# A change to a kernel

A Trainium2 kernel in raw Bass. Each change is traced through the code before it is run; then its result is given, and at the end why.

## The inputs

From the reference program:

~~~python
kernel_name = 'mk_xattn_seq_d1_seqx_r2_51e4e8'
~~~

The reference program's inputs, by name, type and shape:

~~~text
x: float32 [4, 2048, 640]
ctx_768: float32 [4, 154, 384]
L0_xattn_Wq: float32 [640, 640]
L0_xattn_Wk: float32 [384, 640]
L0_xattn_Wv: float32 [384, 640]
L0_xattn_Wq_ca: float32 [4, 640]
L0_xattn_Wk_ca: float32 [384, 640]
L0_xattn_Wv_ca: float32 [384, 640]
L0_xattn_Wout: float32 [640, 640]
L0_xattn_b_out: float32 [640]
~~~

## The kernel

This version passes the check below. Parts that the changes do not touch are left out, as marked.

~~~python
from contextlib import ExitStack
import numpy as np
import concourse.bass as bass
from concourse import mybir
F32 = mybir.dt.float32
F32R = mybir.dt.float32r
ACT = mybir.ActivationFunctionType
ALU = mybir.AluOpType
AX_X = mybir.AxisListType.X
B, S, HID = 4, 2048, 640
HEADS, DH = 8, 80
CAD, TOK, CTX = 384, 4, 154
KEYS = CTX - TOK
SCALE = float(DH) ** -0.5
P = 128
KT = HID // P
CT = CAD // P
CHUNK = 512
CHUNKS = S // CHUNK
ST = CHUNK // P
NST = S // P
VW = DH + 1
REM = KEYS - P
GRP = 4
HT = HEADS * TOK
HALF = HID // 2
BH = B * HT
ROW_OF = np.linspace(0, CAD - 1, S).astype(np.int64)
WIN0 = [int(ROW_OF[CHUNK * i]) for i in range(CHUNKS)]
WIN = max(int(ROW_OF[CHUNK * i + CHUNK - 1]) - WIN0[i] + 1 for i in range(CHUNKS))
TILE_HEADS = [[h for h in range(HEADS) if h * DH < (j + 1) * P and (h + 1) * DH > j * P] for j in range(KT)]
PAIRS = [(j, h) for j in range(KT) for h in TILE_HEADS[j]]
PAIR_AT = {jh: n for n, jh in enumerate(PAIRS)}
BANK_HEADS = [[0, 1, 2], [3, 4, 5], [6, 7]]
def score_runs():
    runs = []
    for bank, heads in enumerate(BANK_HEADS):
        for j in range(KT):
            own = [h for h in TILE_HEADS[j] if h in heads]
            if own:
                runs.append((bank, j, own[0], len(own)))
    return runs
RUNS = score_runs()
SLOTS = S // P
# ... lines 45 to 59 left out
    used, copied, use, bank = [0, 0], [0, 0], {}, 1
    for name in order:
        bank = name[2] if name[0] == "o" else 1 - bank
        use[name] = (bank, used[bank], copied[bank])
# ... lines 64 to 66 left out
X_EARLY = [[], [0], [2], []]
X_LATE = [[], [1], [3, 4], []]
GATHER_AT = 1
T_USE, T_USED, T_COPIED = turns()
T_HIGH = {}
# ... lines 72 to 74 left out
T_HIGHS = len(T_HIGH)
START = 1
GX = CHUNKS * KT
RUNG = 16
DIFF = TOK - 1
YW = HEADS * DIFF
SW = YW + 1
GYW = YW + TOK
PHASES, GROUPS = 2, 4
UNITS = CHUNKS * CT * GROUPS
M_BANKS = 3
T_BANK = 2
E_BUFS = 3
E_W = GROUPS * CAD
def constants():
# ... lines 90 to 95 left out
    pick = np.zeros((CHUNKS, WIN, CHUNK), np.float32)
    for s in range(S):
        pick[s // CHUNK, ROW_OF[s] - WIN0[s // CHUNK], s % CHUNK] = 1
    rem_of = np.zeros((GRP * REM, GRP), np.float32)
    for p in range(GRP * REM):
        rem_of[p, p // REM] = 1
    last_row = np.zeros((1, 1), np.float32)
    hi_lo = np.eye(2, dtype=np.float32)
    spread = np.zeros((1, 1), np.float32)
# ... lines 105 to 107 left out
    def __init__(self, eng, sem, rounds, per_round):
        self.eng, self.sem, self.base, self.per_round, self.n = eng, sem, rounds * per_round, per_round, 0
    def done(self, instruction):
        instruction.then_inc(self.sem, 1)
        self.n += 1
        self.eng.wait_ge(self.sem, self.base + self.n)
    def close(self):
        assert self.n == self.per_round, (self.n, self.per_round)
def cross_attention(nc, x, ctx, Wq, Wk, Wv, Wq_ca, Wk_ca, Wv_ca, Wout, b_out,
                    c_ident, c_head_of, c_block_of, c_pick, c_rem_of, c_last_row, c_hi_lo, c_spread, out):
    with ExitStack() as stack:
        def sb(name, shape, dt=F32):
            return stack.enter_context(nc.sbuf_tensor(name, shape, dt))
        def sem(name):
            return stack.enter_context(nc.semaphore(name))
        ident = sb("ident", [P, P])
        head_of = sb("head_of", [P, KT, HEADS])
        rem_of = sb("rem_of", [GRP * REM, GRP])
        hi_lo = sb("hi_lo", [P, 2])
        wq_h, wq_l = sb("wq_h", [P, KT, HID], F32R), sb("wq_l", [P, KT, HID], F32R)
        wo_h, wo_l = sb("wo_h", [P, KT, HID], F32R), sb("wo_l", [P, KT, HID], F32R)
        vw2_b = sb("vw2_b", [3 * HT + 2, HID], F32R)
        vw2_all = nc.dram_tensor("vw2_all", (3, B * HT, HID), F32, kind="Internal").ap()
        gyw_b = sb("gyw_b", [P, len(PAIRS), GYW])
        gyw_all = nc.dram_tensor("gyw_all", (B, P, len(PAIRS) * GYW), F32, kind="Internal").ap()
# ... lines 133 to 137 left out
        wv = y_flat[:, CT * HID:2 * CT * HID].rearrange("p (k n) -> p k n", k=CT)
# ... lines 139 to 143 left out
        gst = sb("gst", [P, ST, HEADS, RUNG])
# ... lines 145 to 155 left out
        pick = sb("pick", [WIN, CHUNK])
        p2_rows = sb("p2_rows", [3 * HT + 2, 2, CHUNK], F32R)
        keys_h, keys_l = sb("keys_h", [P, len(PAIRS), KEYS], F32R), sb("keys_l", [P, len(PAIRS), KEYS], F32R)
        v_main = sb("v_main", [P, HEADS, VW])
        v_rem = sb("v_rem", [GRP * REM, 2, GRP, VW])
        v_tail = sb("v_tail", [REM, HID])
        qt_h, qt_l = sb("qt_h", [P, KT, CHUNK], F32R), sb("qt_l", [P, KT, CHUNK], F32R)
        g = qt_l[:, 0:CHUNKS, :].rearrange("p j s -> p (j s)")
        neg_max = sb("neg_max", [P, 2, HEADS])
        o_rec = sb("o_rec", [P, HEADS])
        ot_h, ot_l = sb("ot_h", [P, 2, HID], F32R), sb("ot_l", [P, 2, HID], F32R)
        work = sb("work", [P, E_BUFS * E_W])
        at = 0
        probs = work[:, at:at + HEADS * KEYS].rearrange("p (h k) -> p h k", h=HEADS)
        at += HEADS * KEYS
        probs_rem = work[:, at:at + HEADS * REM].rearrange("p (h k) -> p h k", h=HEADS)
        at += HEADS * REM
        probs_t = work[:, at:at + (HEADS + 2) * P].rearrange("p (h k) -> p h k", h=HEADS + 2)
        at += (HEADS + 2) * P
        o_norm = work[:, at:at + HID]
        at += HID
        o_tile = work[:, at:at + 2 * HID].rearrange("p (k n) -> p k n", k=2)
        assert at + 2 * HID <= E_BUFS * E_W
        e_buf = [work[:, n * E_W:(n + 1) * E_W].rearrange("p (j c) -> p j c", j=GROUPS) for n in range(E_BUFS)]
        xt = work[:, 0:KT * CHUNK].rearrange("p (k s) -> p k s", k=KT)
        enc_t = work[:, KT * CHUNK:KT * CHUNK + CT * KEYS].rearrange("p (c k) -> p c k", c=CT)
        stage_w = xc[:, 0:KT, :]
        wq_t = [xc[:, KT + j, :] for j in range(3)] + [o_norm[:, :], probs_t[:, 5:10, :].rearrange("p a b -> p (a b)")]
        vw2_h, vw2_l = ot_h[:, 0, :], ot_l[:, 0, :]
# ... lines 185 to 188 left out
        k2_bd = probs_t[:, 0:KT, :]
        wqca_in, bias_in, ca_rows = o_tile[0:TOK, 0, :], o_tile[3 * HT:3 * HT + 2, 0, :], o_tile[0:B * TOK, 1, 0:CAD]
        bias_tmp = o_tile[3 * HT:3 * HT + 2, 1, :]
        probs_flat = probs[:, :, :].rearrange("p a b -> p (a b)")
        small_n, kv2_n = CT * B * TOK + KT * TOK, 2 * KT * B * TOK
        small_t = probs_flat[:, 0:small_n]
        ca_t = small_t[:, 0:CT * B * TOK].rearrange("p (k n) -> p k n", k=CT)
        wqca_t = small_t[:, CT * B * TOK:].rearrange("p (k n) -> p k n", k=KT)
        kv2_t = probs_flat[:, small_n:small_n + kv2_n].rearrange("p (a j n) -> p a j n", a=2, j=KT)
        v2_at = small_n + kv2_n
        v2_bd = probs_flat[:, v2_at:v2_at + KT * BH].rearrange("p (k n) -> p k n", k=KT)
        ps_t = stack.enter_context(nc.psum_tensor("ps_t", [P, 2, 512], F32))
        ps_s = stack.enter_context(nc.psum_tensor("ps_s", [P, 3, 512], F32))
        ps_w = stack.enter_context(nc.psum_tensor("ps_w", [P, 3, 512], F32))
# ... lines 203 to 210 left out
        dve_setup, dve_ca, dve_split, dve_max, dve_z, dve_p2, dve_tile = (
            sem("dve_setup"), sem("dve_ca"), sem("dve_split"), sem("dve_max"), sem("dve_z"), sem("dve_p2"),
            sem("dve_tile"))
        kv_in, enc_full, enc_ready, kv_full, keys_ready, vals_ready, v_rem_in = (
            sem("kv_in"), sem("enc_full"), sem("enc_ready"), sem("kv_full"), sem("keys_ready"),
            sem("vals_ready"), sem("v_rem_in"))
        keys_high = sem("keys_high")
        y_ones = sem("y_ones")
        xc_in = [sem("xc_in0"), sem("xc_in1")]
# ... lines 220 to 229 left out
        pick_in, p2c_ready = sem("pick_in"), sem("p2c_ready")
        vw2_out, vw2_in, t_high = sem("vw2_out"), sem("vw2_in"), sem("t_high")
        t_full, t_free = [sem("t_full0"), sem("t_full1")], [sem("t_free0"), sem("t_free1")]
        s_full, nmax_ready, p_ready, rem_ready = sem("s_full"), sem("nmax_ready"), sem("p_ready"), sem("rem_ready")
        ov_full, on_ready, ot_high, ot_low, y_full, ya_ready, y_ready = (
            sem("ov_full"), sem("on_ready"), sem("ot_high"), sem("ot_low"), sem("y_full"),
            sem("ya_ready"), sem("y_ready"))
        stored = [sem("stored0"), sem("stored1")]
        x_rows = x.rearrange("b (c t p) n -> (b c) p t n", t=ST, p=P)
        out_rows = out.rearrange("b (n p) h -> (b n) p h", p=P)
        SETUP_LOADS = 12
        KV_LOADS = 6
        block = stack.enter_context(nc.Block())
        def bank_of(use):
            return T_USE[use][0]
        def filled(b, use):
            return b * T_USED[T_USE[use][0]] + T_USE[use][1] + 1
        def before(b, use):
            return START + b * T_COPIED[T_USE[use][0]] + T_USE[use][2]
        def copied(b, use):
            return before(b, use) + 1
# ... lines 251 to 253 left out
        z_banks = [ps_s[0:WIN, 1, :], ps_s[0:WIN, 0, :]]
        def gy(bank):
            return ps_w[:, bank, 0:2 * HEADS * GYW].rearrange("p (t h n) -> p t h n", t=2, h=HEADS)
        def unit(u):
            phase, v = divmod(u, UNITS)
            q, v = divmod(v, CT * GROUPS)
            ct, r = divmod(v, GROUPS)
            return phase, q, ct, r, ps_s[:, u % M_BANKS, :]
        @block.sync
        def _(sp):
# ... lines 264 to 270 left out
            with sp.Fori(0, B) as b:
# ... lines 272 to 281 left out
                def load_x(i, k):
                    sp.dma_start(xc[:, k * ST:(k + 1) * ST, :],
                                 x_rows[bass.ds(b * CHUNKS + i, 1)].rearrange("a p t n -> p (a t) n")).then_inc(xc_in[k], 16)
# ... lines 285 to 288 left out
                for i in range(2, CHUNKS):
                    sp.wait_ge(gx_turned, b * GX + (i - 1) * KT)
                    load_x(i, i % 2)
                sp.wait_ge(vw2_out, 16 * 3)
                for r in range(3):
                    sp.dma_start(vw2_b[r * HT:(r + 1) * HT, :].bitcast(F32), vw2_all[r, bass.ds(b * HT, HT), :]).then_inc(vw2_in, 16)
                sp.wait_ge(vals_ready, b + 1)
                for q in range(GRP):
                    sp.dma_start(v_rem[q * REM:(q + 1) * REM, :, q, 0:DH],
                                 v_tail[:, :].rearrange("p (r q d) -> p r q d", r=2, q=GRP)[:, :, q, :]).then_inc(v_rem_in, 16)
                for i in range(2):
                    sp.wait_ge(gx_turned, b * GX + (i + 3) * KT)
                    load_x(i, i)
                for c in range(CHUNKS):
                    if c:
                        sp.wait_ge(t_full[bank_of(("gather", c - 1))], filled(b, ("gather", c - 1)))
                    sp.dma_start(pick[:, :], c_pick[c]).then_inc(pick_in, 16)
                    if 1 <= c < CHUNKS - 1:
# ... lines 307 to 309 left out
        def _(pe):
            def mm(out, lhs, rhs, start, stop):
                return nc.tensor.matmul(out, lhs, rhs, start=start, stop=stop, skip_group_check=True)
            def mm3(out, lhs_h, lhs_l, rhs_h, rhs_l, start, stop):
                mm(out, lhs_h, rhs_h, start, False)
                mm(out, lhs_h, rhs_l, False, False)
                return mm(out, lhs_l, rhs_h, False, stop)
            def turned(out, in_):
                k = in_.shape[0]
                return nc.tensor.transpose(out, in_, ident[0:k, 0:k])
            pe.wait_ge(su_wq_in, 16 * 2)
            def turn_wq(dst, j):
                for k in range(KT):
                    last = turned(dst[:, k * P:(k + 1) * P], stage_w[:, k, j * P:(j + 1) * P])
                return last
# ... lines 325 to 356 left out
            def turn_x(k, kt, bank, full):
                for t in range(ST):
                    last = turned(bank[:, t * P:(t + 1) * P], xc[:, k * ST + t, kt * P:(kt + 1) * P])
                last.then_inc(full, 1)
            with pe.Fori(0, B) as b:
                pe.wait_ge(kv_in, 16 * KV_LOADS * (b + 1))
                pe.wait_ge(y_ready, START + b * NST)
                for c in range(CT):
                    turned(ps_t[:, 0, c * KEYS:c * KEYS + P], ctx_in[:, 0, c * P:(c + 1) * P])
                    last = turned(ps_t[:, 0, c * KEYS + P:(c + 1) * KEYS], ctx_in[0:REM, 1, c * P:(c + 1) * P])
                last.then_inc(enc_full, 1)
                pe.wait_ge(enc_ready, b + 1)
                for j in range(KT):
                    for c in range(CT):
                        mm(ps_s[:, j // 3, j % 3 * KEYS:(j % 3 + 1) * KEYS], wk[:, c, j * P:(j + 1) * P],
                           enc_t[:, c, :], c == 0, c == CT - 1)
                for half in range(2):
                    cols = slice(half * HALF, (half + 1) * HALF)
                    tail = (ps_s[0:REM, 2, 0:HALF], ps_t[0:REM, 1, 0:HALF])[half]
                    for c in range(CT):
                        mm(ps_w[:, half, 0:HALF], enc_t[:, c, 0:P], wv[:, c, cols], c == 0, c == CT - 1)
                    for c in range(CT):
                        mm(tail, enc_t[:, c, P:KEYS], wv[:, c, cols], c == 0, c == CT - 1)
                for c in range(CT):
                    last = turned(ps_w[:, 2, c * TOK:(c + 1) * TOK], ca_rows4[:, c * P:(c + 1) * P])
                last.then_inc(kv_full, 1)
                pe.wait_ge(vals_ready, b + 1)
                def turn_base(a):
                    for c in range(CT):
                        last = turned(ps_w[:, a, c * P:(c + 1) * P], cst[:, c, a, :])
                    last.then_inc(ca_base_full, 1)
                def products(i, kt):
                    pe.wait_ge(xt_copied, b * GX + i * KT + kt + 1)
                    if kt == 0 and i == 0:
                        pe.wait_ge(ca_base_ready, PHASES * (b + 1))
                    if kt == 0 and i:
                        pe.wait_ge(y_copied, (b * CHUNKS + i) * 2)
                    h0, hs, n0 = TILE_HEADS[kt][0], len(TILE_HEADS[kt]), PAIR_AT[(kt, TILE_HEADS[kt][0])]
                    for t in range(ST):
                        at = t % 2 * HEADS * GYW + h0 * GYW
                        last = mm(ps_w[:, t // 2, at:at + hs * GYW], xt[:, kt, t * P:(t + 1) * P],
                                  gyw_b[:, n0:n0 + hs, :].rearrange("p n k -> p (n k)"), kt == 0 and t % 2 == 0, kt == KT - 1)
                    last.then_inc(gx_used, 1)
                def turn_g(i):
                    pe.wait_ge(g_split, (b * CHUNKS + i + 1) * 2)
                    if i:
                        pe.wait_ge(g_ready, b * CHUNKS + i)
                    for t in range(ST):
                        last = turned(ps_w[:, 2, t * P:(t + 1) * P], gst[:, t, :, :].rearrange("p h k -> p (h k)"))
                    last.then_inc(gt_full, 1)
# ... lines 407 to 419 left out
                def max_units(first, n):
                    for u in range(first, first + n):
                        max_unit(u)
# ... lines 423 to 446 left out
                def turn_ca(a):
                    pe.wait_ge(cst_max, b * PHASES + a + 1)
                    for c in range(CT):
                        last = turned(ps_s[:, T_BANK, c * P:(c + 1) * P], cst[:, c, a, :])
                    last.then_inc(ca_full, 1)
# ... lines 452 to 464 left out
                def weigh(a, st):
                    n = a * NST + st
                    pe.wait_ge(w_ready, b * PHASES * NST * 2 + n * 2 + 2)
                    if st == 0 and a == 0:
                        pe.wait_ge(y_ones, 2 * (b + 1))
                    if st == 0 and a:
                        pe.wait_ge(ssum_ready, b * PHASES + a)
                    for j in range(GROUPS):
                        last = mm(ps_w[32 * j:32 * (j + 1), 2, 0:CAD], y_all[:, st, 2 * j + a, :], e_buf[n % E_BUFS][:, j, :],
                                  st == 0, st == NST - 1)
                    last.then_inc(w_used, 1)
                def turn_z(a):
                    pe.wait_ge(ssum_ready, b * PHASES + a + 1)
                    for w in range(CHUNKS):
                        last = turned(z_banks[a][:, w * P:(w + 1) * P], ssum[:, WIN0[w]:WIN0[w] + WIN])
                    last.then_inc(z_full, 1)
# ... lines 481 to 493 left out
                    weigh(1, st)
                    if st == 2:
                        turn_z(0)
                pe.wait_ge(v_rem_in, 16 * GRP * (b + 1))
                tile0, chunk0 = b * SLOTS, b * CHUNKS
                def turn_for_q(c, kts):
                    if 0 in kts:
                        pe.wait_ge(xc_in[c % 2], 16 * (b * CHUNKS + 2 + c // 2 + 1))
                    for kt in kts:
                        use = ("x", c, kt)
                        pe.wait_ge(t_free[bank_of(use)], before(b, use))
                        turn_x(c % 2, kt, ps_t[:, bank_of(use), :], t_full[bank_of(use)])
# ... lines 506 to 520 left out
                def gather(c):
                    use = ("gather", c)
                    pe.wait_ge(pick_in, 16 * (chunk0 + c + 1))
                    pe.wait_ge(p2c_ready, chunk0 + c + 1)
                    pe.wait_ge(t_free[bank_of(use)], before(b, use))
                    mm(ps_t[0:3 * HT, bank_of(use), :], p2_chunk[:, :], pick[:, :], True, True).then_inc(t_full[bank_of(use)], 1)
# ... lines 527 to 544 left out
                def turn_weights(s, parts):
                    if parts[0] == 0:
                        if s:
                            pe.wait_ge(ot_low, tile0 + s)
                        pe.wait_ge(p_ready, tile0 + s + 1)
                    else:
                        pe.wait_ge(rem_ready, tile0 + s + 1)
                    for part in parts:
                        use = ("p", s, part)
                        bank = bank_of(use)
                        pe.wait_ge(t_free[bank], before(b, use))
                        if part < 2:
                            for q in range(GRP):
                                last = turned(ps_t[:, bank, q * P:(q + 1) * P], probs[:, GRP * part + q, 0:P])
                        else:
                            for r in range(2):
                                last = turned(ps_t[0:GRP * REM, bank, r * P:(r + 1) * P],
                                              probs_rem[:, GRP * r:GRP * (r + 1), :].rearrange("p q k -> p (q k)"))
                        last.then_inc(t_full[bank], 1)
                def values(s):
                    banks = (2, 0)
                    for r in range(2):
                        use = ("p", s, r)
                        pe.wait_ge(t_free[bank_of(use)], copied(b, use))
                        if r == 1:
                            pe.wait_ge(ya_ready, START + tile0 + s)
                        for q in range(GRP):
                            h = GRP * r + q
                            mm(ps_w[:, banks[r], q * VW:(q + 1) * VW], probs_t[:, h, :], v_main[:, h, :], q == 0, False)
                    use = ("p", s, 2)
                    pe.wait_ge(t_free[bank_of(use)], copied(b, use))
                    for r in range(2):
                        mm(ps_w[:, banks[r], 0:GRP * VW], probs_t[0:GRP * REM, HEADS + r, :],
                           v_rem[:, r, :, :].rearrange("p q v -> p (q v)"), False, True).then_inc(ov_full, 1)
                def turn_o(s):
                    pe.wait_ge(on_ready, tile0 + s + 1)
                    for bank in range(2):
                        pe.wait_ge(t_free[bank], before(b, ("o", s, bank)))
                    for j in range(KT):
                        last = turned(ps_t_flat[:, j * P:(j + 1) * P], o_norm[:, j * P:(j + 1) * P])
                        if j in (3, 4):
                            last.then_inc(t_full[j - 3], 1)
# ... lines 587 to 636 left out
        def _(act):
# ... lines 638 to 651 left out
            for r, part in enumerate((vw2_h, vw2_l, vw2_h)):
                act.dma_start(vw2_all[r], part.bitcast(F32)).then_inc(vw2_out, 16)
            with act.Fori(0, B) as b:
                act.wait_ge(enc_full, b + 1)
                nc.scalar.activation(enc_t[:, :, :].rearrange("p c k -> p (c k)"), ps_t[:, 0, 0:CT * KEYS], copy).then_inc(enc_ready, 1)
                act.wait_ge(kv_full, b + 1)
                for half in range(2):
                    nc.scalar.activation(v_main[:, half * GRP:(half + 1) * GRP, 0:DH],
                                         ps_w[:, half, 0:HALF].rearrange("p (h d) -> p h d", h=GRP), copy)
                    tail = (ps_s[0:REM, 2, 0:HALF], ps_t[0:REM, 1, 0:HALF])[half]
                    last = nc.scalar.activation(v_tail[:, half * HALF:(half + 1) * HALF], tail, copy)
                last.then_inc(vals_ready, 1)
                def copy_x(m):
                    i, kt = divmod(m, KT)
                    act.wait_ge(gx_turned, b * GX + m + 1)
                    if i:
                        act.wait_ge(gx_used, b * GX + m - KT + 1)
                    nc.scalar.activation(xt[:, kt, :], gx_banks[m % 2], copy).then_inc(xt_copied, 1)
                def copy_y(i):
                    for bank in range(2):
                        act.wait_ge(g_split, (b * CHUNKS + i) * 2 + bank + 1)
                        st = i * ST + 2 * bank
                        nc.scalar.activation(y_all[:, st:st + 2, :, 0:YW], gy(bank)[:, :, :, 0:YW], copy).then_inc(y_copied, 1)
                def copy_g(i):
                    act.wait_ge(gt_full, b * CHUNKS + i + 1)
                    nc.scalar.activation(g[:, i * CHUNK:(i + 1) * CHUNK], ps_w[:, 2, :], copy).then_inc(g_ready, 1)
# ... lines 678 to 707 left out
                def high(dst, use):
                    act.wait_ge(t_full[bank_of(use)], filled(b, use))
                    nc.scalar.activation(dst, ps_t[:, bank_of(use), :], copy).then_inc(t_high, 1)
                for kt in range(KT):
                    high(xt_h[:, kt, :], ("x", 0, kt))
                act.wait_ge(s2_ready, START + b + 1)
                nc.scalar.activation(p2[:, :, :], s2[:, :, :], exp, scale=SCALE).then_inc(e2_ready, 1)
                def turned_weights(dst, src, use):
                    act.wait_ge(t_full[bank_of(use)], filled(b, use))
                    nc.scalar.activation(dst, src, copy).then_inc(t_free[bank_of(use)], 1)
                def weights(s):
                    if s:
                        use = ("p", s - 1, 1)
                        act.wait_ge(t_full[bank_of(use)], filled(b, use))
                    act.wait_ge(nmax_ready, tile0 + s + 1)
                    for h in range(HEADS):
                        bank, c = h // 3, h % 3
                        last = nc.scalar.activation(probs[:, h, :], ps_s[:, bank, c * KEYS:(c + 1) * KEYS], exp,
                                                    bias=neg_max[:, s % 2, h:h + 1], scale=SCALE)
                    last.then_inc(p_ready, 1)
                def store(s):
                    act.wait_ge(y_ready, START + tile0 + s + 1)
                    act.dma_start(out_rows[bass.ds(tile0 + s, 1)].rearrange("a p n -> p (a n)"),
                                  o_tile[:, s % 2, :]).then_inc(stored[s % 2], 16)
# ... lines 732 to 734 left out
                for s in range(SLOTS):
                    c, t = divmod(s, ST)
                    if t == ST - 1 and c + 1 < CHUNKS:
                        for j in range(KT):
                            high(qt_h[:, j, :], ("q", c + 1, j))
                    use = ("p", s, 0)
                    turned_weights(probs_t[:, 0:GRP, :], ps_t[:, bank_of(use), :].rearrange("p (r s) -> p r s", r=GRP), use)
                    if s + 1 < SLOTS:
                        weights(s + 1)
                    use = ("p", s, 2)
                    turned_weights(probs_t[0:GRP * REM, HEADS:HEADS + 2, :],
                                   ps_t[0:GRP * REM, bank_of(use), 0:2 * P].rearrange("p (r s) -> p r s", r=2), use)
                    if s > 1:
                        store(s - 2)
                    if c + 1 < CHUNKS:
# ... lines 750 to 759 left out
        def _(pool):
            for b in range(B):
                pool.wait_ge(kv_full, b + 1)
                nc.gpsimd.memset(y_all[:, :, :, YW:SW], 1.0).then_inc(y_ones, 1)
                nc.gpsimd.memset(y_all[:, :, :, SW:SW + 7], 0.0).then_inc(y_ones, 1)
        @block.vector
        def _(dve):
            v = nc.vector
            steps = Steps(dve, dve_setup, 0, 0)
            for started in (s2_ready, y_ready, ya_ready, *t_free, *stored):
                dve.sem_inc(started, START)
            v.memset(p2_rows[3 * HT:3 * HT + 2, :, :].bitcast(F32), 1.0)
            v.memset(v_main[:, :, DH:VW], 1.0)
            v.memset(cst[:, :, :, :], 0.0)
            v.memset(gst[:, :, :, 3 * TOK + 2:RUNG], 0.0)
            v.memset(gst[:, :, :, 3 * TOK:3 * TOK + 2], 1.0)
            steps.done(v.memset(v_rem[:, :, :, :], 0.0))
            dve.wait_ge(su_turned, 1)
            for j, src in enumerate((ps_t_flat, ps_s_flat, ps_w_flat)):
                v.tensor_copy(wq_t[j], src[:, 0:HID])
            n = CT * B * TOK + KT * TOK
            v.tensor_copy(small_t, ps_s[:, 2, 0:n]).then_inc(su_turned_ready, 1)
            dve.wait_ge(su_turned_ready, 1)
            for r in range(2):
                v.tensor_copy(v_rem[:, r, :, DH], rem_of[:, :])
            rows = slice(3 * HT, 3 * HT + 2)
            steps.done(v.tensor_copy(vw2_b[rows, :], bias_in))
            steps.done(v.tensor_tensor(bias_tmp, bias_in, vw2_b[rows, :], ALU.subtract))
# ... lines 788 to 829 left out
            with dve.Fori(0, B) as b:
# ... lines 831 to 843 left out
                def k_psum(j):
                    return ps_s[:, j // 3, j % 3 * KEYS:(j % 3 + 1) * KEYS]
# ... lines 846 to 869 left out
                def unit_maxima(first, n):
                    for u in range(first, first + n):
                        _, q, ct, r, bank = unit(u)
                        dve.wait_ge(max_full, b * PHASES * UNITS + u + 1)
                        n = ct * GROUPS + r
                        v.tensor_reduce(unit_max[:, n, q:q + 1], bank, AX_X, ALU.max).then_inc(max_free, 1)
                maxima = Steps(dve, dve_max, b, 2 * PHASES)
                def place_maxima(a):
                    dve.wait_ge(max_free, b * PHASES * UNITS + (a + 1) * UNITS)
                    maxima.done(v.tensor_reduce(row_max[:, :, :].rearrange("p c r -> p (c r)"), unit_max[:, :, :], AX_X, ALU.max))
                    at = RUNG * a + 3 * TOK
                    high, low = by_rung[:, :, a, :, at], by_rung[:, :, a, :, at + 1]
                    maxima.done(v.tensor_scalar(high.bitcast(F32R), row_max[:, :, :], -1.0, None, ALU.mult))
                    v.scalar_tensor_tensor(low.bitcast(F32R), row_max[:, :, :], -1.0, high, ALU.mult, ALU.subtract).then_inc(cst_max, 1)
                    dve.wait_ge(ca_full, b * PHASES + a + 1)
                    v.tensor_copy(ca_mat[:, a, :], ps_s[:, T_BANK, 0:CAD]).then_inc(ca_ready, 1)
# ... lines 886 to 899 left out
                def head_means(a):
                    dve.wait_ge(z_full, b * PHASES + a + 1)
                    z = z_banks[a].rearrange("p (n k) -> p n k", k=32)
                    zs.done(v.reciprocal(z_rec[:, :], z[:, :, YW]))
                    v.tensor_tensor(z_norm[:, :, :], z[:, :, 0:YW],
                                    z_rec[:, :].unsqueeze(2).broadcast_to([WIN, CHUNKS * GROUPS, YW]), ALU.mult).then_inc(z_done, 1)
                    dve.wait_ge(z_done, b * PHASES + a + 1)
                    zs.done(v.tensor_reduce(s2_diff[:, a, :, :], z_norm[:, :, :].rearrange("p (w j) k -> p w k j", j=GROUPS),
                                            AX_X, ALU.add))
                head_means(0)
                tile0 = b * SLOTS
                def low(dst, high_part, use):
                    dve.wait_ge(t_high, b * T_HIGHS + T_HIGH[use] + 1)
                    v.tensor_tensor(dst, ps_t[:, bank_of(use), :], high_part, ALU.subtract).then_inc(t_free[bank_of(use)], 1)
# ... lines 914 to 936 left out
                def pick_window(c):
                    v.tensor_copy(p2_chunk[:, :], p2_rep[:, c, :, :].rearrange("p r n -> p (r n)")).then_inc(p2c_ready, 1)
                def picked(c):
                    use = ("gather", c)
                    dve.wait_ge(t_full[bank_of(use)], filled(b, use))
                    steps.done(v.tensor_copy(p2_rows[0:3 * HT, c % 2, :], ps_t[0:3 * HT, bank_of(use), :]))
                    low_rows = slice(2 * HT, 3 * HT)
                    v.tensor_tensor(p2_rows[low_rows, c % 2, :], ps_t[low_rows, bank_of(use), :], p2_rows[low_rows, c % 2, :],
                                    ALU.subtract).then_inc(t_free[bank_of(use)], 1)
                def maximum(s):
                    dve.wait_ge(s_full, tile0 + s + 1)
                    v.tensor_reduce(neg_max[:, s % 2, 0:6].rearrange("p (a h) -> p a h", a=2),
                                    ps_s[:, 0:2, 0:3 * KEYS].rearrange("p a (h k) -> p a h k", h=3), AX_X, ALU.max)
                    steps.done(v.tensor_reduce(neg_max[:, s % 2, 6:8], ps_s[:, 2, 0:2 * KEYS].rearrange("p (h k) -> p h k", h=2),
                                               AX_X, ALU.max))
                    v.tensor_scalar(neg_max[:, s % 2, :], neg_max[:, s % 2, :], -SCALE, None, ALU.mult).then_inc(nmax_ready, 1)
                def remaining(s):
                    dve.wait_ge(p_ready, tile0 + s + 1)
                    v.tensor_copy(probs_rem[:, :, :], probs[:, :, P:KEYS]).then_inc(rem_ready, 1)
                def turned_weights(s):
                    use = ("p", s, 1)
                    dve.wait_ge(t_full[bank_of(use)], filled(b, use))
                    v.tensor_copy(probs_t[:, GRP:HEADS, :],
                                  ps_t[:, bank_of(use), :].rearrange("p (r s) -> p r s", r=GRP)).then_inc(t_free[bank_of(use)], 1)
                def normalise(s):
                    for r in range(2):
                        dve.wait_ge(ov_full, (tile0 + s) * 2 + r + 1)
                        o = ps_w[:, 2 if r == 0 else 0, 0:GRP * VW].rearrange("p (q v) -> p q v", q=GRP)
                        steps.done(v.reciprocal(o_rec[:, r * GRP:(r + 1) * GRP], o[:, :, DH]))
                        last = v.tensor_tensor(o_norm[:, r * HALF:(r + 1) * HALF].rearrange("p (q d) -> p q d", q=GRP),
                                               o[:, :, 0:DH],
                                               o_rec[:, r * GRP:(r + 1) * GRP].unsqueeze(2).broadcast_to([P, GRP, DH]), ALU.mult)
                    last.then_inc(on_ready, 1)
                def add_rows(s, half):
                    c, t = divmod(s, ST)
                    if half == 0:
                        dve.wait_ge(stored[s % 2], START + 16 * (b * (SLOTS // 2) + s // 2))
                    dve.wait_ge(y_full, (tile0 + s) * 2 + half + 1)
                    cols = slice(half * HALF, (half + 1) * HALF)
                    v.tensor_tensor(o_tile[:, s % 2, cols], ps_w[:, half, 0:HALF], xc[:, c % 2 * ST + t, cols],
                                    ALU.add).then_inc((ya_ready, y_ready)[half], 1)
# ... lines 978 to 980 left out
                maximum(0)
                for s in range(SLOTS):
                    c, t = divmod(s, ST)
                    remaining(s)
                    if t == ST - 1 and c + 1 < CHUNKS:
                        for j in range(KT):
                            low(qt_l[:, j, :], qt_h[:, j, :], ("q", c + 1, j))
# ... lines 988 to 1012 left out
_INS = ["x", "ctx_768", "L0_xattn_Wq", "L0_xattn_Wk", "L0_xattn_Wv", "L0_xattn_Wq_ca", "L0_xattn_Wk_ca",
        "L0_xattn_Wv_ca", "L0_xattn_Wout", "L0_xattn_b_out"]
_CONSTS = ["ident", "head_of", "block_of", "pick", "rem_of", "last_row", "hi_lo", "spread"]
def kernel(**inputs):
# ... lines 1017 to 1021 left out
    for name, a in [(n, inputs[n]) for n in _INS] + [(n, consts[n]) for n in _CONSTS]:
        a = np.ascontiguousarray(a)
        arrays[f"in_{name}_dram"] = a
        args.append(nc.dram_tensor(f"in_{name}_dram", a.shape, mybir.dt.from_np(a.dtype), kind="ExternalInput").ap())
    out = nc.dram_tensor("out_dram", (B, S, HID), F32, kind="ExternalOutput").ap()
# ... lines 1027 to 1030 left out
~~~

## The check

Each version is built for the chip and then run in the instruction-level simulator with its race detector on. The run must end, and the outputs must be finite and agree with the reference within bounds. A version can fail by a data race, a semaphore race, a deadlock, NaN or inf, wrong values, a read of memory that it has not written, or a refusal by the build. The simulator fills memory that was never written with NaN and refuses most reads of bytes that still belong to an earlier tile.

## Change 1, to the kernel above

~~~diff
--- before.py
+++ after.py
@@ -22,6 +22,12 @@
 VW = DH + 1
 REM = KEYS - P
 GRP = 4
+KR = 120
+VT = HEADS * KEYS // KR
+VT_HALF = VT // 2
+V_HEADS = [sorted({f // KEYS for f in (KR * n, KR * n + KR - 1)}) for n in range(VT_HALF)]
+V_SHARED = [n for n in range(VT_HALF) if len(V_HEADS[n]) == 2]
+ENC_W = max(KR * n % KEYS for n in range(VT_HALF)) + KR
 HT = HEADS * TOK
 HALF = HID // 2
 BH = B * HT
@@ -96,9 +102,10 @@
     pick = np.zeros((CHUNKS, WIN, CHUNK), np.float32)
     for s in range(S):
         pick[s // CHUNK, ROW_OF[s] - WIN0[s // CHUNK], s % CHUNK] = 1
-    rem_of = np.zeros((GRP * REM, GRP), np.float32)
-    for p in range(GRP * REM):
-        rem_of[p, p // REM] = 1
+    rem_of = np.zeros((KR, len(V_SHARED), 2), np.float32)
+    for m, n in enumerate(V_SHARED):
+        for p in range(KR):
+            rem_of[p, m, (KR * n + p) // KEYS - V_HEADS[n][0]] = 1
     last_row = np.zeros((1, 1), np.float32)
     hi_lo = np.eye(2, dtype=np.float32)
     spread = np.zeros((1, 1), np.float32)
@@ -122,7 +129,7 @@
             return stack.enter_context(nc.semaphore(name))
         ident = sb("ident", [P, P])
         head_of = sb("head_of", [P, KT, HEADS])
-        rem_of = sb("rem_of", [GRP * REM, GRP])
+        rem_of = sb("rem_of", [KR, len(V_SHARED), 2])
         hi_lo = sb("hi_lo", [P, 2])
         wq_h, wq_l = sb("wq_h", [P, KT, HID], F32R), sb("wq_l", [P, KT, HID], F32R)
         wo_h, wo_l = sb("wo_h", [P, KT, HID], F32R), sb("wo_l", [P, KT, HID], F32R)
@@ -156,9 +163,7 @@
         pick = sb("pick", [WIN, CHUNK])
         p2_rows = sb("p2_rows", [3 * HT + 2, 2, CHUNK], F32R)
         keys_h, keys_l = sb("keys_h", [P, len(PAIRS), KEYS], F32R), sb("keys_l", [P, len(PAIRS), KEYS], F32R)
-        v_main = sb("v_main", [P, HEADS, VW])
-        v_rem = sb("v_rem", [GRP * REM, 2, GRP, VW])
-        v_tail = sb("v_tail", [REM, HID])
+        v_all = sb("v_all", [KR, 2, VT_HALF, 2, VW])
         qt_h, qt_l = sb("qt_h", [P, KT, CHUNK], F32R), sb("qt_l", [P, KT, CHUNK], F32R)
         g = qt_l[:, 0:CHUNKS, :].rearrange("p j s -> p (j s)")
         neg_max = sb("neg_max", [P, 2, HEADS])
@@ -166,19 +171,17 @@
         ot_h, ot_l = sb("ot_h", [P, 2, HID], F32R), sb("ot_l", [P, 2, HID], F32R)
         work = sb("work", [P, E_BUFS * E_W])
         at = 0
-        probs = work[:, at:at + HEADS * KEYS].rearrange("p (h k) -> p h k", h=HEADS)
+        probs = work[:, at:at + HEADS * KEYS]
         at += HEADS * KEYS
-        probs_rem = work[:, at:at + HEADS * REM].rearrange("p (h k) -> p h k", h=HEADS)
-        at += HEADS * REM
-        probs_t = work[:, at:at + (HEADS + 2) * P].rearrange("p (h k) -> p h k", h=HEADS + 2)
-        at += (HEADS + 2) * P
+        probs_t = work[:, at:at + VT * P].rearrange("p (n k) -> p n k", n=VT)
+        at += VT * P
         o_norm = work[:, at:at + HID]
         at += HID
         o_tile = work[:, at:at + 2 * HID].rearrange("p (k n) -> p k n", k=2)
         assert at + 2 * HID <= E_BUFS * E_W
         e_buf = [work[:, n * E_W:(n + 1) * E_W].rearrange("p (j c) -> p j c", j=GROUPS) for n in range(E_BUFS)]
         xt = work[:, 0:KT * CHUNK].rearrange("p (k s) -> p k s", k=KT)
-        enc_t = work[:, KT * CHUNK:KT * CHUNK + CT * KEYS].rearrange("p (c k) -> p c k", c=CT)
+        enc_t = work[:, 0:CT * ENC_W].rearrange("p (c k) -> p c k", c=CT)
         stage_w = xc[:, 0:KT, :]
         wq_t = [xc[:, KT + j, :] for j in range(3)] + [o_norm[:, :], probs_t[:, 5:10, :].rearrange("p a b -> p (a b)")]
         vw2_h, vw2_l = ot_h[:, 0, :], ot_l[:, 0, :]
@@ -189,14 +192,13 @@
         k2_bd = probs_t[:, 0:KT, :]
         wqca_in, bias_in, ca_rows = o_tile[0:TOK, 0, :], o_tile[3 * HT:3 * HT + 2, 0, :], o_tile[0:B * TOK, 1, 0:CAD]
         bias_tmp = o_tile[3 * HT:3 * HT + 2, 1, :]
-        probs_flat = probs[:, :, :].rearrange("p a b -> p (a b)")
         small_n, kv2_n = CT * B * TOK + KT * TOK, 2 * KT * B * TOK
-        small_t = probs_flat[:, 0:small_n]
+        small_t = probs[:, 0:small_n]
         ca_t = small_t[:, 0:CT * B * TOK].rearrange("p (k n) -> p k n", k=CT)
         wqca_t = small_t[:, CT * B * TOK:].rearrange("p (k n) -> p k n", k=KT)
-        kv2_t = probs_flat[:, small_n:small_n + kv2_n].rearrange("p (a j n) -> p a j n", a=2, j=KT)
+        kv2_t = probs[:, small_n:small_n + kv2_n].rearrange("p (a j n) -> p a j n", a=2, j=KT)
         v2_at = small_n + kv2_n
-        v2_bd = probs_flat[:, v2_at:v2_at + KT * BH].rearrange("p (k n) -> p k n", k=KT)
+        v2_bd = probs[:, v2_at:v2_at + KT * BH].rearrange("p (k n) -> p k n", k=KT)
         ps_t = stack.enter_context(nc.psum_tensor("ps_t", [P, 2, 512], F32))
         ps_s = stack.enter_context(nc.psum_tensor("ps_s", [P, 3, 512], F32))
         ps_w = stack.enter_context(nc.psum_tensor("ps_w", [P, 3, 512], F32))
@@ -211,9 +213,9 @@
         dve_setup, dve_ca, dve_split, dve_max, dve_z, dve_p2, dve_tile = (
             sem("dve_setup"), sem("dve_ca"), sem("dve_split"), sem("dve_max"), sem("dve_z"), sem("dve_p2"),
             sem("dve_tile"))
-        kv_in, enc_full, enc_ready, kv_full, keys_ready, vals_ready, v_rem_in = (
+        kv_in, enc_full, enc_ready, kv_full, keys_ready, vals_ready = (
             sem("kv_in"), sem("enc_full"), sem("enc_ready"), sem("kv_full"), sem("keys_ready"),
-            sem("vals_ready"), sem("v_rem_in"))
+            sem("vals_ready"))
         keys_high = sem("keys_high")
         y_ones = sem("y_ones")
         xc_in = [sem("xc_in0"), sem("xc_in1")]
@@ -230,7 +232,7 @@
         pick_in, p2c_ready = sem("pick_in"), sem("p2c_ready")
         vw2_out, vw2_in, t_high = sem("vw2_out"), sem("vw2_in"), sem("t_high")
         t_full, t_free = [sem("t_full0"), sem("t_full1")], [sem("t_free0"), sem("t_free1")]
-        s_full, nmax_ready, p_ready, rem_ready = sem("s_full"), sem("nmax_ready"), sem("p_ready"), sem("rem_ready")
+        s_full, nmax_ready, p_ready = sem("s_full"), sem("nmax_ready"), sem("p_ready")
         ov_full, on_ready, ot_high, ot_low, y_full, ya_ready, y_ready = (
             sem("ov_full"), sem("on_ready"), sem("ot_high"), sem("ot_low"), sem("y_full"),
             sem("ya_ready"), sem("y_ready"))
@@ -254,6 +256,11 @@
         z_banks = [ps_s[0:WIN, 1, :], ps_s[0:WIN, 0, :]]
         def gy(bank):
             return ps_w[:, bank, 0:2 * HEADS * GYW].rearrange("p (t h n) -> p t h n", t=2, h=HEADS)
+        def v_psum(n):
+            wide = 2 * len(V_HEADS[n]) * DH
+            bank = {1: ps_w[:, 0, :], 2: ps_w[:, 1, :], 3: ps_s[:, 2, :]}.get(n, ps_t[:, 1, :])
+            at = 2 * DH if n == VT_HALF - 1 else 0
+            return bank[0:KR, at:at + wide].rearrange("p (r n) -> p r n", r=2)
         def unit(u):
             phase, v = divmod(u, UNITS)
             q, v = divmod(v, CT * GROUPS)
@@ -292,10 +299,6 @@
                 sp.wait_ge(vw2_out, 16 * 3)
                 for r in range(3):
                     sp.dma_start(vw2_b[r * HT:(r + 1) * HT, :].bitcast(F32), vw2_all[r, bass.ds(b * HT, HT), :]).then_inc(vw2_in, 16)
-                sp.wait_ge(vals_ready, b + 1)
-                for q in range(GRP):
-                    sp.dma_start(v_rem[q * REM:(q + 1) * REM, :, q, 0:DH],
-                                 v_tail[:, :].rearrange("p (r q d) -> p r q d", r=2, q=GRP)[:, :, q, :]).then_inc(v_rem_in, 16)
                 for i in range(2):
                     sp.wait_ge(gx_turned, b * GX + (i + 3) * KT)
                     load_x(i, i)
@@ -365,18 +368,16 @@
                     turned(ps_t[:, 0, c * KEYS:c * KEYS + P], ctx_in[:, 0, c * P:(c + 1) * P])
                     last = turned(ps_t[:, 0, c * KEYS + P:(c + 1) * KEYS], ctx_in[0:REM, 1, c * P:(c + 1) * P])
                 last.then_inc(enc_full, 1)
-                pe.wait_ge(enc_ready, b + 1)
+                pe.wait_ge(enc_ready, 2 * (b + 1))
                 for j in range(KT):
                     for c in range(CT):
                         mm(ps_s[:, j // 3, j % 3 * KEYS:(j % 3 + 1) * KEYS], wk[:, c, j * P:(j + 1) * P],
-                           enc_t[:, c, :], c == 0, c == CT - 1)
-                for half in range(2):
-                    cols = slice(half * HALF, (half + 1) * HALF)
-                    tail = (ps_s[0:REM, 2, 0:HALF], ps_t[0:REM, 1, 0:HALF])[half]
+                           enc_t[:, c, 0:KEYS], c == 0, c == CT - 1)
+                for n in range(VT_HALF):
+                    at, lo, hi = KR * n % KEYS, V_HEADS[n][0] * DH, (V_HEADS[n][-1] + 1) * DH
                     for c in range(CT):
-                        mm(ps_w[:, half, 0:HALF], enc_t[:, c, 0:P], wv[:, c, cols], c == 0, c == CT - 1)
-                    for c in range(CT):
-                        mm(tail, enc_t[:, c, P:KEYS], wv[:, c, cols], c == 0, c == CT - 1)
+                        mm(v_psum(n), enc_t[:, c, at:at + KR], wv[:, c, :].rearrange("p (r n) -> p r n", r=2)[:, :, lo:hi],
+                           c == 0 and n < VT_HALF - 1, c == CT - 1)
                 for c in range(CT):
                     last = turned(ps_w[:, 2, c * TOK:(c + 1) * TOK], ca_rows4[:, c * P:(c + 1) * P])
                 last.then_inc(kv_full, 1)
@@ -494,7 +495,6 @@
                     weigh(1, st)
                     if st == 2:
                         turn_z(0)
-                pe.wait_ge(v_rem_in, 16 * GRP * (b + 1))
                 tile0, chunk0 = b * SLOTS, b * CHUNKS
                 def turn_for_q(c, kts):
                     if 0 in kts:
@@ -547,35 +547,28 @@
                         if s:
                             pe.wait_ge(ot_low, tile0 + s)
                         pe.wait_ge(p_ready, tile0 + s + 1)
-                    else:
-                        pe.wait_ge(rem_ready, tile0 + s + 1)
                     for part in parts:
                         use = ("p", s, part)
                         bank = bank_of(use)
                         pe.wait_ge(t_free[bank], before(b, use))
-                        if part < 2:
-                            for q in range(GRP):
-                                last = turned(ps_t[:, bank, q * P:(q + 1) * P], probs[:, GRP * part + q, 0:P])
-                        else:
-                            for r in range(2):
-                                last = turned(ps_t[0:GRP * REM, bank, r * P:(r + 1) * P],
-                                              probs_rem[:, GRP * r:GRP * (r + 1), :].rearrange("p q k -> p (q k)"))
+                        for n in range(GRP * part, min(GRP * (part + 1), VT)):
+                            q = n - GRP * part
+                            last = turned(ps_t[0:KR, bank, q * P:(q + 1) * P], probs[:, KR * n:KR * (n + 1)])
                         last.then_inc(t_full[bank], 1)
                 def values(s):
                     banks = (2, 0)
-                    for r in range(2):
-                        use = ("p", s, r)
-                        pe.wait_ge(t_free[bank_of(use)], copied(b, use))
-                        if r == 1:
+                    for n in range(VT):
+                        r, m = divmod(n, VT_HALF)
+                        if n % GRP == 0:
+                            use = ("p", s, n // GRP)
+                            pe.wait_ge(t_free[bank_of(use)], copied(b, use))
+                        if n == VT_HALF:
                             pe.wait_ge(ya_ready, START + tile0 + s)
-                        for q in range(GRP):
-                            h = GRP * r + q
-                            mm(ps_w[:, banks[r], q * VW:(q + 1) * VW], probs_t[:, h, :], v_main[:, h, :], q == 0, False)
-                    use = ("p", s, 2)
-                    pe.wait_ge(t_free[bank_of(use)], copied(b, use))
-                    for r in range(2):
-                        mm(ps_w[:, banks[r], 0:GRP * VW], probs_t[0:GRP * REM, HEADS + r, :],
-                           v_rem[:, r, :, :].rearrange("p q v -> p (q v)"), False, True).then_inc(ov_full, 1)
+                        h0, hs = V_HEADS[m][0], len(V_HEADS[m])
+                        last = mm(ps_w[:, banks[r], h0 * VW:(h0 + hs) * VW], probs_t[0:KR, n, :],
+                                  v_all[:, r, m, 0:hs, :].rearrange("p i v -> p (i v)"), m == 0, m == VT_HALF - 1)
+                        if m == VT_HALF - 1:
+                            last.then_inc(ov_full, 1)
                 def turn_o(s):
                     pe.wait_ge(on_ready, tile0 + s + 1)
                     for bank in range(2):
@@ -653,13 +646,14 @@
                 act.dma_start(vw2_all[r], part.bitcast(F32)).then_inc(vw2_out, 16)
             with act.Fori(0, B) as b:
                 act.wait_ge(enc_full, b + 1)
-                nc.scalar.activation(enc_t[:, :, :].rearrange("p c k -> p (c k)"), ps_t[:, 0, 0:CT * KEYS], copy).then_inc(enc_ready, 1)
+                enc_psum = ps_t[:, 0, 0:CT * KEYS].rearrange("p (c k) -> p c k", c=CT)
+                nc.scalar.activation(enc_t[:, :, 0:KEYS], enc_psum, copy).then_inc(enc_ready, 1)
+                nc.scalar.activation(enc_t[:, :, KEYS:ENC_W], enc_psum[:, :, 0:ENC_W - KEYS], copy).then_inc(enc_ready, 1)
                 act.wait_ge(kv_full, b + 1)
-                for half in range(2):
-                    nc.scalar.activation(v_main[:, half * GRP:(half + 1) * GRP, 0:DH],
-                                         ps_w[:, half, 0:HALF].rearrange("p (h d) -> p h d", h=GRP), copy)
-                    tail = (ps_s[0:REM, 2, 0:HALF], ps_t[0:REM, 1, 0:HALF])[half]
-                    last = nc.scalar.activation(v_tail[:, half * HALF:(half + 1) * HALF], tail, copy)
+                for n in range(VT_HALF):
+                    for i in range(len(V_HEADS[n])):
+                        last = nc.scalar.activation(v_all[:, :, n, i, 0:DH], v_psum(n)[:, :, i * DH:(i + 1) * DH], copy,
+                                                    scale=rem_of[:, V_SHARED.index(n), i:i + 1] if n in V_SHARED else 1.0)
                 last.then_inc(vals_ready, 1)
                 def copy_x(m):
                     i, kt = divmod(m, KT)
@@ -715,14 +709,20 @@
                 def turned_weights(dst, src, use):
                     act.wait_ge(t_full[bank_of(use)], filled(b, use))
                     nc.scalar.activation(dst, src, copy).then_inc(t_free[bank_of(use)], 1)
+                def remaining_weights(s):
+                    use = ("p", s, 2)
+                    turned_weights(probs_t[0:KR, 2 * GRP:VT, :],
+                                   ps_t[0:KR, bank_of(use), 0:(VT - 2 * GRP) * P].rearrange("p (r s) -> p r s", s=P), use)
                 def weights(s):
                     if s:
                         use = ("p", s - 1, 1)
                         act.wait_ge(t_full[bank_of(use)], filled(b, use))
                     act.wait_ge(nmax_ready, tile0 + s + 1)
                     for h in range(HEADS):
+                        if s and (h + 1) * KEYS > 2 * GRP * KR >= h * KEYS:
+                            remaining_weights(s - 1)
                         bank, c = h // 3, h % 3
-                        last = nc.scalar.activation(probs[:, h, :], ps_s[:, bank, c * KEYS:(c + 1) * KEYS], exp,
+                        last = nc.scalar.activation(probs[:, h * KEYS:(h + 1) * KEYS], ps_s[:, bank, c * KEYS:(c + 1) * KEYS], exp,
                                                     bias=neg_max[:, s % 2, h:h + 1], scale=SCALE)
                     last.then_inc(p_ready, 1)
                 def store(s):
@@ -738,12 +738,11 @@
                         for j in range(KT):
                             high(qt_h[:, j, :], ("q", c + 1, j))
                     use = ("p", s, 0)
-                    turned_weights(probs_t[:, 0:GRP, :], ps_t[:, bank_of(use), :].rearrange("p (r s) -> p r s", r=GRP), use)
+                    turned_weights(probs_t[0:KR, 0:GRP, :], ps_t[0:KR, bank_of(use), :].rearrange("p (r s) -> p r s", r=GRP), use)
                     if s + 1 < SLOTS:
                         weights(s + 1)
-                    use = ("p", s, 2)
-                    turned_weights(probs_t[0:GRP * REM, HEADS:HEADS + 2, :],
-                                   ps_t[0:GRP * REM, bank_of(use), 0:2 * P].rearrange("p (r s) -> p r s", r=2), use)
+                    else:
+                        remaining_weights(s)
                     if s > 1:
                         store(s - 2)
                     if c + 1 < CHUNKS:
@@ -769,11 +768,12 @@
             for started in (s2_ready, y_ready, ya_ready, *t_free, *stored):
                 dve.sem_inc(started, START)
             v.memset(p2_rows[3 * HT:3 * HT + 2, :, :].bitcast(F32), 1.0)
-            v.memset(v_main[:, :, DH:VW], 1.0)
+            for r in range(2):
+                for i in range(2):
+                    v.memset(v_all[:, r, :, i, DH:VW], 1.0)
             v.memset(cst[:, :, :, :], 0.0)
             v.memset(gst[:, :, :, 3 * TOK + 2:RUNG], 0.0)
-            v.memset(gst[:, :, :, 3 * TOK:3 * TOK + 2], 1.0)
-            steps.done(v.memset(v_rem[:, :, :, :], 0.0))
+            steps.done(v.memset(gst[:, :, :, 3 * TOK:3 * TOK + 2], 1.0))
             dve.wait_ge(su_turned, 1)
             for j, src in enumerate((ps_t_flat, ps_s_flat, ps_w_flat)):
                 v.tensor_copy(wq_t[j], src[:, 0:HID])
@@ -781,7 +781,7 @@
             v.tensor_copy(small_t, ps_s[:, 2, 0:n]).then_inc(su_turned_ready, 1)
             dve.wait_ge(su_turned_ready, 1)
             for r in range(2):
-                v.tensor_copy(v_rem[:, r, :, DH], rem_of[:, :])
+                v.tensor_copy(v_all[:, r, V_SHARED[0]:V_SHARED[-1] + 1, :, DH], rem_of[:, :, :])
             rows = slice(3 * HT, 3 * HT + 2)
             steps.done(v.tensor_copy(vw2_b[rows, :], bias_in))
             steps.done(v.tensor_tensor(bias_tmp, bias_in, vw2_b[rows, :], ALU.subtract))
@@ -950,14 +950,11 @@
                     steps.done(v.tensor_reduce(neg_max[:, s % 2, 6:8], ps_s[:, 2, 0:2 * KEYS].rearrange("p (h k) -> p h k", h=2),
                                                AX_X, ALU.max))
                     v.tensor_scalar(neg_max[:, s % 2, :], neg_max[:, s % 2, :], -SCALE, None, ALU.mult).then_inc(nmax_ready, 1)
-                def remaining(s):
-                    dve.wait_ge(p_ready, tile0 + s + 1)
-                    v.tensor_copy(probs_rem[:, :, :], probs[:, :, P:KEYS]).then_inc(rem_ready, 1)
                 def turned_weights(s):
                     use = ("p", s, 1)
                     dve.wait_ge(t_full[bank_of(use)], filled(b, use))
-                    v.tensor_copy(probs_t[:, GRP:HEADS, :],
-                                  ps_t[:, bank_of(use), :].rearrange("p (r s) -> p r s", r=GRP)).then_inc(t_free[bank_of(use)], 1)
+                    v.tensor_copy(probs_t[0:KR, GRP:2 * GRP, :],
+                                  ps_t[0:KR, bank_of(use), :].rearrange("p (r s) -> p r s", r=GRP)).then_inc(t_free[bank_of(use)], 1)
                 def normalise(s):
                     for r in range(2):
                         dve.wait_ge(ov_full, (tile0 + s) * 2 + r + 1)
@@ -981,7 +978,6 @@
                 maximum(0)
                 for s in range(SLOTS):
                     c, t = divmod(s, ST)
-                    remaining(s)
                     if t == ST - 1 and c + 1 < CHUNKS:
                         for j in range(KT):
                             low(qt_l[:, j, :], qt_h[:, j, :], ("q", c + 1, j))
~~~

### Trace

1. Hunks in order.
   - Constants: KR=120, VT=1200/120=10, VT_HALF=5. V_HEADS = [0],[0,1],[1,2],[2,3],[3]; V_SHARED=[1,2,3]; ENC_W=max(0,120,90,60,30)+120=240.
   - `rem_of` becomes a [120,3,2] mask.
   - `v_all` [120,2,5,2,81] replaces `v_main`, `v_rem`, `v_tail`.
   - `work` is re-laid: `probs` 0:1200, `probs_t` 1200:2480, `o_norm` 2480:3120, `o_tile` 3120:4400. `enc_t` moves to 0:720.
   - Setup aliases are taken from the flat `probs`. `v_rem_in` and `rem_ready` go. `v_psum` is added.
   - SP loses the `vals_ready` wait and four DMAs.
   - PE: `enc_ready` at 2(b+1), new V matmuls, ten 120-column transposes, ten value matmuls.
   - ACT: two encoder copies, masked V copies, and the part 2 copy inside `weights`.
   - DVE: new memsets and ones column; `remaining` is gone.

2. Space. `v_all` takes 6480 bytes per partition against 2592+2592+2560=7744 removed, and `rem_of` grows from 16 to 24. Use shrinks. `o_tile` ends at 4400, below 4608, so the assert holds.

3. Encoder window. Columns 0:150 hold keys 0..149 and 150:240 repeat keys 0..89. For n=1, at=120, the slice 120:240 gives keys 120..149 then 0..89, which are flat indices 120..239. For n=4, at=30, keys 30..149 match 480..599. ACT increments `enc_ready` once per copy and PE waits for 2(b+1), so both have landed. Whether an omitted line also waits on `enc_ready` cannot be seen.

4. Does `enc_t` at 0:720 trample live data? For b>0, PE waits `y_ready, START + b * NST` before the transposes that raise `enc_full`, so every `probs` read is over. For b=0 the old users are `small_t` 0:68, `kv2_t` 68:228 and `v2_bd` 228:868. Of these, `ca_t` (in `small_t`) and `v2_bd` feed setup matmuls, which precede the encoder transposes on PE; the Trainium skill's tensor engine page states that matmuls complete in program order; `kv2_t` and `wqca_t` are not matmul operands, and what orders their reads is in omitted lines. The setup lines themselves are partly omitted. At the other end, `copy_x` writes `xt` over `enc_t` only after ACT's `kv_full` wait, raised by a transpose behind all reads of `enc_t`.

5. V matmuls. n=0 writes ps_t[1] columns 0:160, n=1 ps_w[0] 0:320, n=2 ps_w[1] 0:320, n=3 ps_s[2] 0:320, n=4 ps_t[1] 160:320. Keys use ps_s[0] and ps_s[1], ca rows ps_w[2], so no overlap. Is n=4 wrong, never having start set? The Trainium skill's PSUM page states that a first matmul clears the bits of the whole bank on the quadrants written. n=0 with start covers 120 partitions, four quadrants, so columns 160:320 are clear. At c=0, n=4 overwrites, then accumulates. Had n=4 set start, n=0 would only have lost its bits after finishing. The rhs `wv` view is [128,2,hs*80], matching out [120,2,hs*80]; head 4r+h lands at r,h.

6. V copies. `v_all[:, :, n, i, 0:DH]` and `v_psum(n)[:, :, i*DH:(i+1)*DH]` are both [120,2,80]. The scale is a [120,1] pointer, and the Trainium skill's ScalarE page allows a pointer scale per partition. n=1: rows p<30 carry 1 for head 0, the rest 1 for head 1. Slot i=1 of n=0 and n=4 is never filled in 0:80, but values reads `0:hs` with hs=1 there. `rem_of` is read by DVE in setup already; its load and wait are in omitted lines, and ACT reads it only after `kv_full`.

7. Denominator column. The memsets put 1.0 in every column 80, then `tensor_copy(v_all[:, r, 1:4, :, DH], rem_of)` moves [120,3,2]. Between them stands `steps.done` on the last memset, and VectorE is strict FIFO. The number of `steps.done` calls stays the same. ACT writes columns 0:80 only, disjoint bytes.

8. Transposes. in [128,120] with the 128 identity gives out [120,128]. Part 0 covers n=0..3, part 1 n=4..7, part 2 n=8,9. All copies take 0:KR partitions into the matching slots, and `probs_t[0:KR, n, :]` is [120,128].

9. Value matmuls. r=0: m=0 starts, writing columns 0:81; m=1 writes 0:162, adding to head 0 and overwriting head 1, whose bits are clear; m=2 writes 81:243; m=3 162:324; m=4 243:324 with stop and `ov_full`. Waits: n=0 on part 0, n=4 on part 1, n=8 on part 2, and n=5 on `ya_ready` before bank 0. The counts of `ov_full` per tile stay at two.

10. `probs` is no longer backed up by `probs_rem`. Can `weights(s+1)` overwrite columns 960:1200 too soon? It first waits `t_full` for part 1, so 0:960 has been read. Heads 0..5 write 0:900. At h=6, 1050 > 960 >= 900, so `remaining_weights(s)` waits for part 2 before head 6 writes 900:1050. h=5 gives 900>960 false and h=7 gives 960>=1050 false: one call per s. s=15 uses the else branch. That closes the hazard.

11. Could that wait deadlock? ACT now needs part 2 of s before `p_ready(s+1)`. PE needs part 2 for `values(s)`, and `turn_weights(s+1, ...)` waits for `ot_low`, which follows tile s. ACT's part 0 copy is already behind it, and no later ACT copy was needed by the old order either, since part 2 preceded `store` and the later highs. Part 2 follows part 0 in the call order implied by `parts[0] == 0`, so `p_ready(s)` is met; the calls themselves are omitted. t_free counts per bank keep the same order of copies.

12. What did DVE's dropped `p_ready` wait protect? `low(qt_l...)` at t=3 overwrites what scores(s) reads. It waits `t_high`, raised by ACT after `weights(s)`, hence after `nmax_ready(s)` and `s_full(s)`; DVE itself also passed `s_full` in `maximum(s)`. For `neg_max`, slot (s+1)%2 was read by `weights(s-1)`. Scores for s+1 must await the exps of tile s to reuse ps_s; that wait is in an omitted function.

13. Removed SP lines: the remaining `load_x` waits on `gx_turned`, at b*GX+15 and +20, and `pick` follows. No remaining reader names `v_rem`. `v_all` is rewritten in b+1 after `kv_full`, behind the `y_ready` wait, so tile 15's reads are done.

14. The new layout against `e_buf`: 0:1536, 1536:3072, 3072:4608. `o_tile` at 3120 still lies only in buffer 2, as before at 3296, so stores in flight meet the same buffer. `o_norm` 2480:3120 straddles 1 and 2; in the batch loop it is written only after `ov_full`, behind all `weigh` matmuls. The setup views `wq_t[3]` 2480:3120, `k2_bd` 1200:1840 and `wq_t[4]` 1840:2480 stay disjoint.

15. Nothing found fails. The riskiest access is head 6's exp over `probs` 900:1050, closed by the `t_full` wait in `remaining_weights`. Residual risk lies in omitted setup lines: the shape of the `rem_of` load, and unseen aliases under the moved `enc_t`. The forecast is a pass.

Verdict before the run: it passes the check (chance of passing: 83 in 100).

### Result

The version passed the check. It also gave the right result on a Trainium2 chip.

## Why change 1 passed

A near version failed with a data race:

~~~text
RaceCondition: Single-core race (core 0)
WRITE(work) without proper synchronization with prior op READ(work) that updates stored0 to 129, but this WRITE only waited on stored0 >= 113. The prior op is SDMA packets on HWDGE queue of Activation (qActDynamicHW) engines 0,1,2,3,4,5,6,7,8,9,10,11,12,13,14,15 (#28 on engine 0).
[cut]
~~~

From that version to this one:

~~~diff
--- before.py
+++ after.py
@@ -182,5 +182,5 @@
         e_buf = [work[:, n * E_W:(n + 1) * E_W].rearrange("p (j c) -> p j c", j=GROUPS) for n in range(E_BUFS)]
         xt = work[:, 0:KT * CHUNK].rearrange("p (k s) -> p k s", k=KT)
-        enc_t = work[:, KT * CHUNK:KT * CHUNK + CT * ENC_W].rearrange("p (c k) -> p c k", c=CT)
+        enc_t = work[:, 0:CT * ENC_W].rearrange("p (c k) -> p c k", c=CT)
         stage_w = xc[:, 0:KT, :]
         wq_t = [xc[:, KT + j, :] for j in range(3)] + [o_norm[:, :], probs_t[:, 5:10, :].rearrange("p a b -> p (a b)")]
~~~

The place most easily broken is where `enc_t` sits in `work`. `ENC_W` is 240, so it is `CT * ENC_W` = 720 columns wide. This version puts it at 0:720, inside `probs` (0:1200) and clear of `o_tile` (3120:4400). Later batches are covered because PE passes `pe.wait_ge(y_ready, START + b * NST)` before raising `enc_full`, so the transposes of `probs` have finished before ACT writes. `copy_x` overwrites it only after `act.wait_ge(kv_full, b + 1)`.

The near version put it at `KT * CHUNK`, 2560:3280, across the first 160 columns of `o_tile` slot 0. `y_ready` shows that a row tile is computed, not that its store has read it. Each batch makes 8 stores on `stored0`, so tile 14's store brings it to 1+16*8 = 129. The last wait, in `add_rows(14)`, asks only 1+16*7 = 113. Those are the message's numbers. It names the store, a DMA on the Activation queue, but not the writer; only `enc_t` differs, so the writer is very likely ACT's encoder copy in the next batch.

In the kernel before the change, `enc_t` ended at 3010 and `o_tile` began at 3296: disjoint columns protected it. The deciding rule, from the message and the code, is that a compute write may overwrite a DMA's source only once the writing engine is ordered after that DMA's completion, here by a wait on its full count.

The trace in hindsight. The forecast was right. Step 4 decided it: `enc_t` at 0:720 is covered by the `y_ready` wait in front and the `kv_full` wait behind. It spoke of `probs` reads and never of the stores in flight; the ranges in step 1 show that those lie elsewhere.

Steps 3, 4, 6, 11 and 12 rested partly on left-out lines. In step 12, the claim about the wait before the next scores was a guess. The pass settles in the simulator the doubts about the `rem_of` load, the order of the part 2 call and the setup views under `enc_t`; the chip run adds only a right result.

To carry over. When a scratch view in a shared buffer grows or its neighbours shift, recompute both ends and list the DMAs still reading each range; a semaphore saying that the data was computed does not say that its store has finished.
